# A change to a kernel

A Trainium2 kernel in raw Bass. Each change is traced through the code before it is run; then its result is given, and at the end why.

## The inputs

The reference program's inputs, by name, type and shape:

~~~text
x: float32 [625, 1024]
src: int32 [10000]
dst: int32 [10000]
L0_gnn_W: float32 [1024, 1024]
L0_gnn_b: float32 [1024]
L0_ffn_lin0_w: float32 [1024, 1024]
L0_ffn_lin0_b: float32 [1024]
L0_ffn_swi1_w1: float32 [1024, 1024]
L0_ffn_swi1_b1: float32 [1024]
L0_ffn_swi1_w2: float32 [1024, 1024]
L0_ffn_swi1_b2: float32 [1024]
L0_ffn_gate_w: float32 [8, 1024]
L0_ffn_exp_w1: float32 [8, 1024, 1024]
L0_ffn_exp_w3: float32 [8, 1024, 1024]
L0_ffn_exp_w2: float32 [8, 1024, 1024]
L0_ffn_sh_w1: float32 [1024, 2048]
L0_ffn_sh_w3: float32 [1024, 2048]
L0_ffn_sh_w2: float32 [2048, 1024]
L0_ffn_lin1_w: float32 [1024, 1024]
L0_ffn_lin1_b: float32 [1024]
L0_ffn_swi2_w1: float32 [1024, 1024]
L0_ffn_swi2_b1: float32 [1024]
L0_ffn_swi2_w2: float32 [1024, 1024]
L0_ffn_swi2_b2: float32 [1024]
~~~

## The kernel

This version passes the check below. Parts that the changes do not touch are left out, as marked.

~~~python
import concourse.bass as bass
from concourse import mybir
from contextlib import ExitStack
T = 625
D = 1024
EDGES = 10000
EXPERTS = 8
TOP = 4
P = 128
KC = D // P
TT = 125
NT = T // TT
HT = 314
TP = 2 * HT
EC = EDGES // TT
GROUPS = (32, 32, 16)
CAP = 344
SLOT_TILES = [(0, P), (P, P), (2 * P, CAP - 2 * P)]
RING = 4
OV_SLOTS = P
OV_ROUNDS = -(-(T - CAP) // OV_SLOTS)
OV_ALL = OV_ROUNDS * OV_SLOTS
UNITS_UP = 2 * KC
UNITS_EXPERT = 3 * KC
U_GNN = 0
U_LIN0 = U_GNN + KC
U_SWI1 = U_LIN0 + KC
U_SHA = U_SWI1 + UNITS_UP
U_EXP = U_SHA + UNITS_EXPERT
U_SHB = U_EXP + EXPERTS * UNITS_EXPERT
U_LIN1 = U_SHB + UNITS_EXPERT
U_SWI2 = U_LIN1 + KC
UNITS = U_SWI2 + UNITS_UP
B_LIN0, B_S1A, B_S1B, B_LIN1, B_S2A, B_S2B = range(6)
def build(nc, x, src, dst, gnn_b, biases, gate, stream, out):
    f32 = mybir.dt.float32
    f32r = mybir.dt.float32r
    f16 = mybir.dt.float16
    bf16 = mybir.dt.bfloat16
    i32 = mybir.dt.int32
    u32 = mybir.dt.uint32
    ALU = mybir.AluOpType
    ACT = mybir.ActivationFunctionType
    AX = mybir.AxisListType
    h_rows_dram = nc.dram_tensor("h_rows_dram", (T, D), f32).ap()
    y_dram = nc.dram_tensor("y_dram", (EXPERTS * CAP, D), f32).ap()
    ov_dram = nc.dram_tensor("ov_dram", (EXPERTS * OV_ALL, D), f32).ap()
    x1_dram = nc.dram_tensor("x1_dram", (T, D), f32).ap()
    ctx = ExitStack()
    with ctx:
        def sb(name, shape, dt):
            return ctx.enter_context(nc.sbuf_tensor(name, shape, dt))
        def sem(name):
            return ctx.enter_context(nc.semaphore(name))
# ... lines 55 to 59 left out
        yrow = sb("yrow", [P, 3, D], f32)
        raw = sb("raw", [P, RING, D], f32)
        w_hi = sb("w_hi", [P, RING, D], f32r)
        w_lo = sb("w_lo", [P, RING, D], f32r)
        silu = sb("silu", [P, TP], f32)
        prod = sb("prod", [P, 2, TP], f32)
        ident = sb("ident", [P, P], f32)
        bias = sb("bias", [P, 6, KC], f32)
        stats = sb("stats", [P, NT, KC, 6], f32)
        sums = sb("sums", [P, 3, NT], f32)
        mv = sb("mv", [P, NT, 2], f32)
        rstd = sb("rstd", [P, NT], f32)
        dis = sb("dis", [P, NT], f32)
        brow = sb("brow", [P, NT], f32)
        ones = sb("ones", [P, 2], f32)
        lg = sb("lg", [P, NT, EXPERTS], f32)
        score = sb("score", [P, NT, EXPERTS], f32)
        rank = sb("rank", [P, NT, EXPERTS], f32)
        mask = sb("mask", [P, NT, EXPERTS], f32)
        mask16 = sb("mask16", [P, NT, EXPERTS], f16)
        slot = sb("slot", [P, NT, EXPERTS], f32)
        ykey = sb("ykey", [P, NT, EXPERTS], f32)
        pick = sb("pick", [P, NT, EXPERTS], f32)
        col1 = sb("col1", [P, NT], f32)
        top_row = sb("top_row", [P, TOP, NT], f32)
        top_idx = sb("top_idx", [P, TOP, NT], u32)
        top_w = sb("top_w", [P, TOP, NT], f32)
        used = sb("used", [P, EXPERTS], f32)
        most = sb("most", [P, 1], f32)
        most_i = sb("most_i", [P, 1], i32)
        ov_idx = sb("ov_idx", [P, TOP, NT], u32)
        ov_w = sb("ov_w", [P, TOP, NT], f32)
        tok_id = sb("tok_id", [P, NT], f16)
        slot_tok = sb("slot_tok", [P, EXPERTS * 3], u32)
        now_tok = sb("now_tok", [P, 3], u32)
        acc = ctx.enter_context(nc.psum_tensor("acc", [P, 8, 512], f32))
        TPB = 4
        def hl(t, n, w):
            return [t[:, s, 0:n * w].rearrange("p (k w) -> p k w", w=w) for s in range(2)]
        a_hi, a_lo = hl(act_a, KC, TP)
        b_hi, b_lo = hl(act_b, KC, TP)
        e_hi, e_lo = hl(act_x, KC, CAP)
        g_hi, g_lo = hl(act_b, KC, CAP)
        xs_hi, xs_lo = hl(act_a, NT, D)
        c_hi, c_lo = hl(act_x, NT, TP)
        counts = gath[:, 0:NT * TP].rearrange("p (i w) -> p i w", w=TP)
        grow = gath[:, 0:3 * D].rearrange("p (s d) -> p s d", d=D)
        gate_raw = gath[:, 0:D]
        gate_hi = act_x[:, 0, 0:D]
        gate_lo = act_x[:, 1, 0:D]
        logits_t = gath[0:EXPERTS, D:D + TP]
        yr = yrow[:, :, :].rearrange("p s d -> p (s d)")
        scratch16 = yr.bitcast(bf16)
        OHR = 4
        oh_dst = scratch16[:, 0:OHR * 626].rearrange("p (s w) -> p s w", w=626)
        oh_src = scratch16[:, OHR * 626:OHR * 626 + OHR * HT].rearrange("p (s w) -> p s w", w=HT)
        onehot = yr.bitcast(f16)[:, 0:2 * NT * CAP].rearrange("p (e i c) -> p e i c", e=2, i=NT)
        iota = yr.bitcast(f16)[:, 3776:3776 + TP]
        tri = yr.bitcast(f16)[:, 4416:4416 + TT]
        full16 = yr.bitcast(f16)[:, 4544:4544 + P]
        lower = yr[:, 2336:2336 + 64].rearrange("p (e j) -> p e j", j=EXPERTS)
        cmp_gt = yr[:, 2400:2400 + 320].rearrange("p (i e j) -> p i e j", i=NT, e=EXPERTS)
        cmp_eq = yr[:, 2720:2720 + 320].rearrange("p (i e j) -> p i e j", i=NT, e=EXPERTS)
        pw = prod[:, :, :].rearrange("p s w -> p (s w)")
        dst_f = pw[:, 0:EC]
        src_f = pw[:, EC:2 * EC]
        src_m = pw[:, 2 * EC:3 * EC]
        src_v = pw[:, 3 * EC:4 * EC]
        idx_i = pw[:, 4 * EC:6 * EC].bitcast(i32)
        upper_i = silu[:, 0:HT].bitcast(i32)
        lower_c = silu[:, HT:2 * HT]
        zeros = pw[:, 800:800 + HT // 2].bitcast(bf16)
        gnn_bb = yr[:, 0:D]
        def acc_dense(s):
            return acc[:, 2 * s:2 * s + 2, 0:HT]
        def halves(t):
            return t.rearrange("p (h n) -> p h n", h=2)
        def back_slot(k):
            return grow[0:TT, k, :] if k < 3 else yrow[0:TT, 0, :]
        def sum_slot(i):
            return yrow[0:TT, 1 + i % 2, :]
        def count_bank(g, i):
            return (NT * g + i) % 8
        def ysum(m):
            return rows[:, :, :].rearrange("p i d -> p (i d)")[:, m * TP:(m + 1) * TP]
        raw_loaded = [sem(f"raw_loaded{s}") for s in range(RING)]
        hi_split = sem("hi_split")
        lo_split = sem("lo_split")
        unit_done = sem("unit_done")
        const_ready = sem("const_ready")
        ident_zero = sem("ident_zero")
        tri_set = sem("tri_set")
        idx_loaded = sem("idx_loaded")
        x_loaded = sem("x_loaded")
        small_loaded = sem("small_loaded")
        onehot_ready = sem("onehot_ready")
        onehot_used = sem("onehot_used")
        counts_done = sem("counts_done")
        counts_read = sem("counts_read")
        banks_read = sem("banks_read")
        gnn_b_loaded = sem("gnn_b_loaded")
# ... lines 161 to 190 left out
        dve_chain = sem("dve_chain")
        chain = [dve_chain, 0]
        out_saved = sem("out_saved")
        class Stage:
            def __init__(self, name, base):
                self.base = base
                self.silu = sem(name + "_silu")
                self.prod = sem(name + "_prod")
                self.hi = sem(name + "_hi")
                self.lo = sem(name + "_lo")
# ... lines 201 to 223 left out
        routed = sem("routed")
# ... lines 225 to 249 left out
        OVS = RING - 1
# ... lines 251 to 277 left out
        def fullest(eng):
            eng.wait_ge(routed, 1)
            return eng.value_load(most_i[0:1, 0:1], min_val=0, max_val=T)
        block = ctx.enter_context(nc.Block())
        @block.sync
        def _(sp):
            sp.dma_start(idx_i[0:TT, 0:EC], dst).then_inc(idx_loaded, 16)
            sp.dma_start(idx_i[0:TT, EC:2 * EC], src).then_inc(idx_loaded, 16)
            sp.dma_start(rows[0:TT, :, :], x.rearrange("(i p) d -> p i d", p=TT)).then_inc(x_loaded, 16)
            for s in range(RING):
# ... lines 288 to 296 left out
        def arrived(eng, u, off):
            s = off % RING
            if isinstance(u, int):
                eng.wait_ge(raw_loaded[s], 16 * ((u + off) // RING + 1))
                if u + off >= RING:
                    eng.wait_ge(unit_done, u + off - RING + 1)
            else:
                eng.wait_ge(raw_loaded[s], u * (16 // RING) + 16 * (off // RING + 1))
                eng.wait_ge(unit_done, u + (off - RING + 1))
            return s
        def split_hi(u, off):
            s = arrived(nc.scalar, u, off)
            nc.scalar.activation(w_hi[:, s, :], raw[:, s, :], ACT.Copy).then_inc(hi_split, 1)
        def split_lo(u, off):
            s = arrived(nc.gpsimd, u, off)
            if isinstance(u, int):
                nc.gpsimd.wait_ge(hi_split, u + off + 1)
            else:
                nc.gpsimd.wait_ge(hi_split, u + (off + 1))
            nc.gpsimd.tensor_tensor(w_lo[:, s, :], raw[:, s, :], w_hi[:, s, :].bitcast(f32),
                                    ALU.subtract).then_inc(lo_split, 1)
        @block.gpsimd
        def _(pool):
            pool.iota(iota[:, :], [[1, TP]], base=0, channel_multiplier=0,
                      allow_small_or_imprecise_dtypes=True).then_inc(const_ready, 1)
            pool.iota(tok_id[:, :], [[TT, NT]], base=0, channel_multiplier=1,
                      allow_small_or_imprecise_dtypes=True).then_inc(const_ready, 1)
            pool.memset(zeros[:, :], 0.0).then_inc(const_ready, 1)
            pool.memset(ones[:, :], 1.0).then_inc(const_ready, 1)
            pool.memset(ident[:, :], 0.0).then_inc(ident_zero, 1)
            pool.wait_ge(ident_zero, 1)
            pool.affine_select(out=ident[:, :], in_=ident[:, :], compare_op=ALU.not_equal, fill=1.0, base=0,
# ... lines 329 to 335 left out
            pool.memset(tri[0:TT, :], 1.0).then_inc(tri_set, 1)
            pool.memset(full16[:, :], 1.0).then_inc(tri_set, 1)
            pool.memset(lower[:, :, :], 1.0).then_inc(tri_set, 1)
            pool.wait_ge(tri_set, 3)
# ... lines 340 to 346 left out
            def gather(e):
                pool.tensor_copy(now_tok[:, :], slot_tok[:, bass.ds(3 * e, 3)]).then_inc(now_ready, 1)
                pool.wait_ge(h_saved, 16)
                pool.wait_ge(now_ready, e + 1)
                pool.sem_inc(gather_go, 1)
                for n, (c0, cn) in enumerate(SLOT_TILES):
                    pool.indirect_dma_start(out=grow[0:cn, n, :], out_offset=None, in_=h_rows_dram,
                                            in_offset=bass.IndirectOffsetOnAxis(ap=now_tok[0:cn, n:n + 1], axis=0)
                                            ).then_inc(gathered, 16)
            for j in range(UNITS_EXPERT):
                if j == 12:
                    pool.wait_ge(routed, 1)
                    pool.wait_ge(tok_copied, 1)
                    pool.wait_ge(ln_tp, 2 * NT)
# ... lines 361 to 363 left out
            def save_y(e):
                pool.wait_ge(y_copied, e * KC + KC)
                pool.sem_inc(save_go, 1)
                for n, (c0, cn) in enumerate(SLOT_TILES):
                    pool.dma_start(y_dram[bass.ds(e * CAP + c0, cn), :],
                                   yrow[0:cn, n, :]).then_inc(y_saved, 16)
# ... lines 370 to 383 left out
            with pool.If(fullest(pool) > CAP):
                pool.wait_ge(y_saved, 16 * 3 * EXPERTS)
                pool.wait_ge(xe_tp, EXPERTS * KC)
                pool.iota(ov_iota, [[1, OV_ALL]], base=CAP, channel_multiplier=0,
                          allow_small_or_imprecise_dtypes=True).then_inc(ov_ready, 1)
                with pool.Fori(0, OV_ROUNDS) as c:
                    with pool.Fori(0, EXPERTS) as e:
# ... lines 391 to 428 left out
        def _(act):
# ... lines 430 to 447 left out
            for i in range(NT):
                act.wait_ge(counts_read, i + 1)
                act.activation(c_hi[0:TT, i, :], counts[0:TT, i, :], ACT.Copy).then_inc(counts_hi, 1)
            act.dma_start(gnn_bb[0:TT, :], gnn_b.partition_broadcast(TT)).then_inc(gnn_b_loaded, 16)
            act.wait_ge(deg_done, 1)
# ... lines 453 to 481 left out
            def linear_hi(st, o_hi, b):
                for m in range(KC):
                    split_hi(st.base, m + 3)
                    act.wait_ge(unit_done, st.base + m + 1)
                    act.activation(halves(o_hi[:, m, :]), acc_dense(m % 2), ACT.Identity,
                                   bias=bias[:, b, m:m + 1]).then_inc(st.hi, 1)
            def gated_pair(st, m, o_hi, b, last=False):
                if st.base + 2 * m + 3 < UNITS:
                    split_hi(st.base, 2 * m + 3)
                act.wait_ge(unit_done, st.base + 2 * m + 1)
                if m >= 1:
                    act.wait_ge(st.prod, m)
                kw = {} if b is None else {"bias": bias[:, b, m:m + 1]}
                act.activation(halves(silu[:, :]), acc_dense(0), ACT.Silu, **kw).then_inc(st.silu, 1)
                if st.base + 2 * m + 4 < UNITS:
                    split_hi(st.base, 2 * m + 4)
# ... lines 498 to 512 left out
            def expert_in_hi(e, m):
                act.wait_ge(xe_tp, e * KC + (m + 1))
                act.activation(e_hi[:, m, :], acc[:, TPB + 2 + m % 2, 0:CAP], ACT.Copy).then_inc(xe_hi, 1)
            for m in range(KC):
                split_hi(U_SHA + UNITS_UP, m + 3)
                act.wait_ge(unit_done, U_SHA + UNITS_UP + m + 1)
                if m == 0:
                    act.wait_ge(h_saved, 16)
                act.activation(halves(ysum(m)), acc_dense(m % 2), ACT.Copy).then_inc(sha_y, 1)
                expert_in_hi(0, m)
            def expert(e, nxt):
                base = e * UNITS_EXPERT + U_EXP
                for m in range(KC):
                    split_hi(base, 2 * m + 3)
                    act.wait_ge(unit_done, base + (2 * m + 1))
                    if m >= 1:
                        act.wait_ge(exp.prod, e * KC + m)
                    act.activation(silu[:, 0:CAP], acc[:, 2 * m % 4, 0:CAP], ACT.Silu).then_inc(exp.silu, 1)
                    split_hi(base, 2 * m + 4)
                    act.wait_ge(exp.prod, e * KC + (m + 1))
                    act.activation(g_hi[:, m, :], prod[:, m % 2, 0:CAP], ACT.Copy).then_inc(exp.hi, 1)
                for m in range(KC):
                    split_hi(base, UNITS_UP + m + 3)
                    act.wait_ge(unit_done, base + (UNITS_UP + m + 1))
                    if m >= 2:
                        act.wait_ge(y_tp, e * KC + (m - 1))
                    act.activation(prod[:, m % 2, 0:CAP], acc[:, m % 4, 0:CAP], ACT.Copy).then_inc(yt_copied, 1)
                    if nxt:
                        expert_in_hi(e + 1, m)
# ... lines 542 to 544 left out
            with act.If(fullest(act) > CAP):
                act.wait_ge(y_tp, EXPERTS * KC)
                with act.Fori(0, OV_ROUNDS) as c:
                    with act.Fori(0, EXPERTS) as e:
                        n = c * EXPERTS + e
                        def load_unit(j, count):
                            act.dma_start(ov_raw, stream[bass.ds(e * UNITS_EXPERT + U_EXP + j, 1), :, :]
                                          .rearrange("u p n -> (u p) n")).then_inc(ov_loaded, 16)
                            act.wait_ge(ov_loaded, count * 16 + 16)
                            act.activation(w_hi[:, OVS, :], ov_raw, ACT.Copy).then_inc(ov_hi, 1)
                            act.wait_ge(ov_unit, count + 1)
# ... lines 556 to 560 left out
                        with act.Fori(0, KC) as m:
                            load_unit(m * 2, n * UNITS_EXPERT + m * 2)
                            load_unit(m * 2 + 1, n * UNITS_EXPERT + m * 2 + 1)
                            act.activation(silu[:, 0:OV_SLOTS], acc[:, 0, 0:OV_SLOTS], ACT.Silu).then_inc(ov_silu, 1)
                            act.wait_ge(ov_prod, n * KC + m + 1)
                            act.activation(g_hi[:, bass.ds(m, 1), 0:OV_SLOTS].rearrange("p m t -> p (m t)"),
# ... lines 567 to 592 left out
        def _(dve):
            def link(ins):
                chain[1] += 1
                ins.then_inc(chain[0], 1)
                dve.wait_ge(chain[0], chain[1])
            dve.wait_ge(idx_loaded, 32)
            dve.tensor_copy(dst_f[0:TT, :], idx_i[0:TT, 0:EC])
            link(dve.tensor_copy(src_f[0:TT, :], idx_i[0:TT, EC:2 * EC]))
            link(dve.tensor_scalar(src_v[0:TT, :], src_f[0:TT, :], float(HT), None, ALU.is_ge))
            link(dve.scalar_tensor_tensor(out=src_m[0:TT, :], in0=src_v[0:TT, :], scalar=-float(HT),
                                          in1=src_f[0:TT, :], op0=ALU.mult, op1=ALU.add))
            link(dve.tensor_scalar(src_v[0:TT, :], src_v[0:TT, :], 4095.0, 1.0, ALU.mult, ALU.add))
            dve.wait_ge(const_ready, 6)
            def onehots(j, s):
                dve.tensor_scalar(oh_dst[0:TT, s, 0:T], iota[0:TT, 0:T], dst_f[0:TT, j], None, ALU.is_equal)
                dve.tensor_scalar(oh_src[0:TT, s, :], iota[0:TT, 0:HT], src_m[0:TT, j], src_v[0:TT, j],
                                  ALU.is_equal, ALU.mult).then_inc(onehot_ready, 1)
            def iteration(it):
                for s in range(OHR):
                    if isinstance(it, int):
                        if it >= 1:
                            dve.wait_ge(onehot_used, it * OHR + s + 1 - OHR)
                        onehots(slice(it * OHR + s, it * OHR + s + 1), s)
                    else:
                        dve.wait_ge(onehot_used, it * OHR + (s + 1 - OHR))
                        onehots(bass.ds(it * OHR + s, 1), s)
            def decode(g, i):
                if i == 0:
                    dve.wait_ge(counts_done, g + 1)
                v = acc[0:TT, count_bank(g, i), 0:HT]
                low, high = counts[0:TT, i, 0:HT], counts[0:TT, i, HT:TP]
                link(dve.tensor_scalar(upper_i[0:TT, :], v, 1.0 / 4096, -0.5 + 2.0 ** -13, ALU.mult, ALU.add))
                if g == 0:
                    dve.scalar_tensor_tensor(out=low, in0=upper_i[0:TT, :], scalar=-4096.0, in1=v,
                                             op0=ALU.mult, op1=ALU.add).then_inc(banks_read, 1)
                    link(dve.tensor_copy(high, upper_i[0:TT, :]))
                else:
                    dve.scalar_tensor_tensor(out=lower_c[0:TT, :], in0=upper_i[0:TT, :], scalar=-4096.0,
                                             in1=v, op0=ALU.mult, op1=ALU.add).then_inc(banks_read, 1)
                    dve.wait_ge(banks_read, NT * g + i + 1)
                    dve.tensor_tensor(low, low, lower_c[0:TT, :], ALU.add)
                    link(dve.tensor_tensor(high, high, upper_i[0:TT, :], ALU.add))
                if g == len(GROUPS) - 1:
                    own = counts[0:TT, i, i * TT:(i + 1) * TT]
                    dve.tensor_tensor(own, own, ident[0:TT, 0:TT], ALU.add).then_inc(counts_read, 1)
            iteration(0)
            with dve.Fori(1, GROUPS[0] // OHR) as it:
                iteration(it)
            at = GROUPS[0] // OHR
            for g in range(1, len(GROUPS)):
                iteration(at)
                decode(g - 1, 0)
                decode(g - 1, 1)
                for i in range(2, NT):
                    iteration(at + i - 1)
                    decode(g - 1, i)
                done, at = at + NT - 1, at + GROUPS[g] // OHR
                if g == 1:
                    dve.wait_ge(squares_ready, 1)
                    dve.tensor_scalar(mv[0:TT, :, 1], sums[0:TT, 1, :], 1.0 / D, 1e-5, ALU.mult,
                                      ALU.add).then_inc(var_ready, 1)
                if done < at:
                    with dve.Fori(done, at) as it:
                        iteration(it)
                if g == 1:
                    dve.wait_ge(root_ready, 1)
                    link(dve.reciprocal(rstd[0:TT, :], rstd[0:TT, :]))
                    dve.tensor_tensor(sums[0:TT, 2, :], sums[0:TT, 0, :], rstd[0:TT, :],
                                      ALU.mult).then_inc(shift_ready, 1)
            for i in range(NT):
                decode(len(GROUPS) - 1, i)
            for i in range(NT):
                dve.wait_ge(counts_hi, i + 1)
                dve.tensor_tensor(c_lo[0:TT, i, :], counts[0:TT, i, :], c_hi[0:TT, i, :].bitcast(f32),
                                  ALU.subtract).then_inc(counts_lo, 1)
            dve.wait_ge(deg_root, 1)
# ... lines 669 to 693 left out
            def tp_tokens(pair, i):
                b = TPB + 2 * pair + (i == 4)
                return acc[0:TT, b, (i % 4) * P:(i % 4) * P + P]
            last_stat = [None]
            def block_stats(m):
                dve.wait_ge(gnn_x1, m + 1)
                for i in range(NT):
                    last_stat[0] = dve.bn_stats(stats[0:TT, i, m, :], rows[0:TT, i, m * P:(m + 1) * P])
# ... lines 702 to 714 left out
            link(a)
            dve.tensor_scalar(mv[0:TT, :, 1], mv[0:TT, :, 1], 1e-5, None, ALU.add).then_inc(ln_var, 1)
            dve.wait_ge(ln_root, 1)
            link(dve.reciprocal(rstd[0:TT, :], rstd[0:TT, :]))
            def ln_low(i):
                for q in range(2):
                    dve.wait_ge(ln_hi, 2 * i + q + 1)
                    o = slice(4 * q, 4 * q + 4), slice(i * TT, (i + 1) * TT)
                    dve.tensor_tensor(a_lo[:, o[0], o[1]],
                                      acc[:, TPB + (2 * i + q) % 4, 0:4 * TT].rearrange("p (k t) -> p k t", k=4),
                                      a_hi[:, o[0], o[1]].bitcast(f32), ALU.subtract).then_inc(ln_lo, 1)
            for i in range(NT):
                if i >= 3:
                    dve.wait_ge(ln_tp, 2 * (i - 2))
                dve.tensor_scalar(grow[0:TT, i % 3, :], rows[0:TT, i, :], mv[0:TT, i, 0:1], rstd[0:TT, i:i + 1],
                                  ALU.subtract, ALU.mult).then_inc(ln_rows, 1)
                if i >= 1:
                    ln_low(i - 1)
            ln_low(NT - 1)
            def linear_lo(st, o_hi, o_lo, b):
                for m in range(KC):
                    dve.wait_ge(st.hi, m + 1)
                    dve.scalar_tensor_tensor(out=halves(o_lo[:, m, :]), in0=acc_dense(m % 2),
                                             scalar=bias[:, b, m:m + 1], in1=halves(o_hi[:, m, :].bitcast(f32)),
                                             op0=ALU.add, op1=ALU.subtract).then_inc(st.lo, 1)
            def gated_pair(st, m, o_hi, o_lo, b, tp=None):
                dve.wait_ge(unit_done, st.base + 2 * m + 2)
                dve.wait_ge(st.silu, m + 1)
                if tp is not None and m >= 2:
                    dve.wait_ge(tp, m - 1)
                if b is None:
                    dve.tensor_tensor(halves(prod[:, m % 2, :]), acc_dense(1), halves(silu[:, :]),
                                      ALU.mult).then_inc(st.prod, 1)
                else:
                    dve.scalar_tensor_tensor(out=halves(prod[:, m % 2, :]), in0=acc_dense(1),
                                             scalar=bias[:, b, m:m + 1], in1=halves(silu[:, :]),
                                             op0=ALU.add, op1=ALU.mult).then_inc(st.prod, 1)
                if o_lo is not None:
                    dve.wait_ge(st.hi, m + 1)
# ... lines 754 to 758 left out
            def h_rows(m):
                dve.wait_ge(h_tp, m + 1)
                if m == 0:
                    dve.wait_ge(x1_saved, 16)
                dve.tensor_copy(rows[0:TT, 0:4, m * P:(m + 1) * P],
                                acc[0:TT, TPB + 2 * (m % 2), :].rearrange("p (i d) -> p i d", d=P))
                dve.tensor_copy(rows[0:TT, 4, m * P:(m + 1) * P], tp_tokens(m % 2, 4)).then_inc(h_copied, 1)
# ... lines 766 to 770 left out
            def bc(ap, axis):
                return ap.unsqueeze(axis)
            def route_scores():
# ... lines 774 to 778 left out
                dve.wait_ge(exped, 1)
                link(dve.tensor_reduce(col1[0:TT, :], score[0:TT, :, :], AX.X, ALU.add))
                link(dve.reciprocal(col1[0:TT, :], col1[0:TT, :]))
                link(dve.tensor_tensor(score[0:TT, :, :], score[0:TT, :, :],
                                       col1[0:TT, :].unsqueeze(2).to_broadcast([TT, NT, EXPERTS]), ALU.mult))
                sj = score[0:TT, :, :].unsqueeze(2).to_broadcast([TT, NT, EXPERTS, EXPERTS])
                se = score[0:TT, :, :].unsqueeze(3).to_broadcast([TT, NT, EXPERTS, EXPERTS])
                dve.wait_ge(tri_set, 5)
                dve.tensor_tensor(cmp_gt[0:TT], sj, se, ALU.is_gt)
                link(dve.tensor_tensor(cmp_eq[0:TT], sj, se, ALU.is_equal))
                link(dve.tensor_tensor(cmp_eq[0:TT], cmp_eq[0:TT],
                                       lower[0:TT].unsqueeze(1).to_broadcast([TT, NT, EXPERTS, EXPERTS]), ALU.mult))
                link(dve.tensor_tensor(cmp_gt[0:TT], cmp_gt[0:TT], cmp_eq[0:TT], ALU.add))
                link(dve.tensor_reduce(rank[0:TT, :, :], cmp_gt[0:TT], AX.X, ALU.add))
                dve.tensor_scalar(mask[0:TT, :, :], rank[0:TT, :, :], float(TOP), None, ALU.is_lt)
                dve.tensor_scalar(mask16[0:TT, :, :], rank[0:TT, :, :], float(TOP), None,
                                  ALU.is_lt).then_inc(mask_ready, 1)
            def picks(rows_of, weights_of, to_rows, to_weights):
                for k in range(TOP):
                    for what, to in ((rows_of, to_rows), (weights_of, to_weights)):
                        link(dve.scalar_tensor_tensor(out=pick[0:TT, :, :], in0=rank[0:TT, :, :], scalar=float(k),
                                                      in1=what[0:TT, :, :], op0=ALU.is_equal, op1=ALU.mult))
                        link(dve.tensor_reduce(to[0:TT, k, :], pick[0:TT, :, :], AX.X, ALU.add))
            def route_slots():
                dve.wait_ge(slots_done, 1)
                pos = acc[0:TT, TPB + 1, 0:NT * EXPERTS].rearrange("p (i e) -> p i e", e=EXPERTS)
                tot = acc[0:TT, TPB + 1, NT * EXPERTS:(NT + 1) * EXPERTS]
                link(dve.tensor_reduce(most[0:TT, :], tot, AX.X, ALU.max))
                link(dve.tensor_copy(most_i[0:TT, :], most[0:TT, :]))
                link(dve.scalar_tensor_tensor(out=slot[0:TT, :, :], in0=pos, scalar=1.0, in1=mask[0:TT, :, :],
                                              op0=ALU.add, op1=ALU.mult))
                link(dve.tensor_scalar(slot[0:TT, :, :], slot[0:TT, :, :], -1.0, None, ALU.add))
                link(dve.tensor_tensor(score[0:TT, :, :], score[0:TT, :, :], mask[0:TT, :, :], ALU.mult))
                link(dve.tensor_reduce(col1[0:TT, :], score[0:TT, :, :], AX.X, ALU.add))
                link(dve.reciprocal(col1[0:TT, :], col1[0:TT, :]))
                link(dve.tensor_tensor(score[0:TT, :, :], score[0:TT, :, :],
                                       col1[0:TT, :].unsqueeze(2).to_broadcast([TT, NT, EXPERTS]), ALU.mult))
                link(dve.scalar_tensor_tensor(out=lg[0:TT, :, :], in0=pos, scalar=float(CAP), in1=score[0:TT, :, :],
                                              op0=ALU.is_lt, op1=ALU.mult))
                for e in range(EXPERTS):
                    last = dve.tensor_scalar(ykey[0:TT, :, e], pos[:, :, e], float(CAP - 1), float(e * CAP),
                                             ALU.min, ALU.add)
                link(last)
                picks(ykey, lg, top_row, top_w)
                dve.tensor_copy(top_idx[0:TT, :, :], top_row[0:TT, :, :]).then_inc(routed, 1)
            def slot_onehots(q):
                if q >= 1:
                    dve.wait_ge(tok_done, q)
                for e in range(2):
                    for i in range(NT):
                        last = dve.tensor_scalar(onehot[0:TT, e, i, :], iota[0:TT, 0:CAP],
                                                 slot[0:TT, i, 2 * q + e:2 * q + e + 1], None, ALU.is_equal)
                last.then_inc(oh_ready, 1)
            def token_lists(q):
                dve.wait_ge(tok_done, q + 1)
                for e in range(2):
                    t = acc[:, TPB + 2, 4 * e:4 * e + 3]
                    c = 3 * (2 * q + e)
                    dve.tensor_copy(slot_tok[:, c:c + 2], t[:, 0:2])
                    last = dve.tensor_copy(slot_tok[0:CAP - 2 * P, c + 2:c + 3], t[0:CAP - 2 * P, 2:3])
                last.then_inc(tok_copied, 1)
            for m in range(KC):
                gated_pair(sha, m, b_hi, b_lo, None)
                if m == 0:
                    dve.wait_ge(logits_summed, 1)
                    dve.tensor_copy(halves(logits_t), acc[0:EXPERTS, TPB:TPB + 2, 0:HT]).then_inc(logits_copied, 1)
                if m == 1:
                    route_scores()
# ... lines 847 to 853 left out
            def expert_in_lo(e, m):
                dve.wait_ge(xe_hi, e * KC + (m + 1))
                dve.tensor_tensor(e_lo[:, m, :], acc[:, TPB + 2 + m % 2, 0:CAP], e_hi[:, m, :].bitcast(f32),
                                  ALU.subtract).then_inc(xe_lo, 1)
            for m in range(KC):
                expert_in_lo(0, m)
            def y_rows(e, m):
                dve.wait_ge(y_tp, e * KC + (m + 1))
                b = acc[:, TPB + m % 2, :]
                cn = CAP - 2 * P
                dve.tensor_copy(yrow[:, 0:2, m * P:(m + 1) * P], b[:, 0:2 * P].rearrange("p (s d) -> p s d", d=P))
                dve.tensor_copy(yrow[0:cn, 2, m * P:(m + 1) * P], b[0:cn, 2 * P:3 * P]).then_inc(y_copied, 1)
            def expert(e, nxt, prev=True):
                base = e * UNITS_EXPERT + U_EXP
                for m in range(KC):
                    dve.wait_ge(unit_done, base + (2 * m + 2))
                    dve.wait_ge(exp.silu, e * KC + (m + 1))
                    dve.tensor_tensor(prod[:, m % 2, 0:CAP], acc[:, (2 * m + 1) % 4, 0:CAP], silu[:, 0:CAP],
                                      ALU.mult).then_inc(exp.prod, 1)
                    dve.wait_ge(exp.hi, e * KC + (m + 1))
                    dve.tensor_tensor(g_lo[:, m, :], prod[:, m % 2, 0:CAP], g_hi[:, m, :].bitcast(f32),
                                      ALU.subtract).then_inc(exp.lo, 1)
                if prev:
                    dve.wait_ge(y_saved, e * (16 * 3))
                for m in range(KC):
                    if m >= 1:
                        y_rows(e, m - 1)
                    if nxt:
                        expert_in_lo(e + 1, m)
                y_rows(e, KC - 1)
# ... lines 884 to 887 left out
            def add_back(i):
                for k in range(TOP):
                    dve.wait_ge(back[k], 16 * (i + 1))
                    w = top_w[0:TT, k, i:i + 1]
                    if k == 0:
                        if i >= 2:
                            dve.wait_ge(sum_tp, 2 * (i - 1))
                        dve.tensor_scalar(sum_slot(i), back_slot(k), w, None, ALU.mult).then_inc(back_used, 1)
                    else:
                        dve.wait_ge(back_used, TOP * i + k)
                        dve.scalar_tensor_tensor(out=sum_slot(i), in0=back_slot(k), scalar=w,
                                                 in1=sum_slot(i), op0=ALU.mult,
                                                 op1=ALU.add).then_inc(back_used, 1)
            ys = rows[:, :, :].rearrange("p i d -> p (i d)")[:, 0:KC * TP].rearrange("p (k t) -> p k t", t=TP)
            def add_tile(i):
                for q in range(2):
                    dve.wait_ge(sum_tp, 2 * i + q + 1)
                    add_to_sum(TPB + q, i, q, sum_used)
            def add_to_sum(bank, i, q, done):
                y = ys[:, 4 * q:4 * q + 4, i * TT:(i + 1) * TT]
                return dve.tensor_tensor(y, y, acc[:, bank, 0:4 * TT].rearrange("p (k t) -> p k t", t=TT),
                                         ALU.add).then_inc(done, 1)
            with dve.If(fullest(dve) > CAP):
                main_chain = chain[:]
                chain[:] = [ov_chain, 0]
                dve.wait_ge(ov_ready, 1)
                with dve.Fori(0, OV_ROUNDS) as c:
                    with dve.Fori(0, EXPERTS) as e:
                        n = c * EXPERTS + e
                        def low_part(count):
                            dve.wait_ge(ov_hi, count + 1)
                            dve.tensor_tensor(w_lo[:, OVS, :], ov_raw, w_hi[:, OVS, :].bitcast(f32),
                                              ALU.subtract).then_inc(ov_lo, 1)
# ... lines 921 to 933 left out
                        with dve.Fori(0, KC) as m:
# ... lines 935 to 938 left out
                            dve.tensor_tensor(prod[:, 0, 0:OV_SLOTS], acc[:, 1, 0:OV_SLOTS], silu[:, 0:OV_SLOTS],
                                              ALU.mult).then_inc(ov_prod, 1)
                            dve.wait_ge(ov_ghi, n * KC + m + 1)
                            at = [t[:, bass.ds(m, 1), 0:OV_SLOTS].rearrange("p m t -> p (m t)")
# ... lines 943 to 945 left out
                        with dve.Fori(0, KC) as m:
                            low_part(n * UNITS_EXPERT + m + UNITS_UP)
                            dve.wait_ge(ov_yx, n * KC + m + 1)
                            dve.tensor_copy(ov_out[:, bass.ds(m * P, P)], acc[:, TPB + 3, 0:P]).then_inc(ov_y, 1)
                for e in range(EXPERTS):
                    last = dve.tensor_scalar(ykey[0:TT, :, e], slot[0:TT, :, e], float(-CAP), 0.0, ALU.add, ALU.max)
# ... lines 952 to 959 left out
                for n in range(NT * TOP):
# ... lines 961 to 963 left out
                    if k == 0:
                        dve.tensor_scalar(ov_out[0:TT, :], ov_in[0:TT, :], w, None, ALU.mult).then_inc(ov_used, 1)
                    else:
                        dve.wait_ge(ov_used, n)
                        dve.scalar_tensor_tensor(out=ov_out[0:TT, :], in0=ov_in[0:TT, :], scalar=w,
                                                 in1=ov_out[0:TT, :], op0=ALU.mult, op1=ALU.add).then_inc(ov_used, 1)
                    if k == TOP - 1:
                        for q in range(2):
# ... lines 972 to 981 left out
            for m in range(KC):
                dve.wait_ge(unit_done, U_SHB + UNITS_UP + m + 1)
                if m == 0:
                    dve.wait_ge(sum_used, 2 * NT)
                dve.tensor_tensor(halves(prod[:, m % 2, :]), acc_dense(m % 2), halves(ysum(m)),
                                  ALU.add).then_inc(shb_sum, 1)
                dve.wait_ge(shb_dhi, m + 1)
                dve.tensor_tensor(a_lo[:, m, :], prod[:, m % 2, :], a_hi[:, m, :].bitcast(f32),
                                  ALU.subtract).then_inc(shb_dlo, 1)
            linear_lo(lin1, b_hi, b_lo, B_LIN1)
            def out_rows(m):
                dve.wait_ge(o_tp, m + 1)
                if m == 0:
                    dve.wait_ge(x1_back, 16)
                r = rows[0:TT, 0:4, m * P:(m + 1) * P]
                dve.tensor_tensor(r, acc[0:TT, TPB + 2 * (m % 2), :].rearrange("p (i d) -> p i d", d=P), r, ALU.add)
                r = rows[0:TT, 4, m * P:(m + 1) * P]
                dve.tensor_tensor(r, tp_tokens(m % 2, 4), r, ALU.add).then_inc(o_rows, 1)
            for m in range(KC):
                gated_pair(swi2, m, None, None, B_S2B, o_tp)
# ... lines 1002 to 1005 left out
        def _(pe):
# ... lines 1007 to 1025 left out
            def column_sums(bank, rhs, done):
                for r in range(NT):
                    for i in range(NT):
                        last = pe.matmul(acc[0:TT, bank, r:r + 1], counts[0:TT, i, r * TT:(r + 1) * TT], rhs(i),
                                         start=(i == 0), stop=(i == NT - 1))
                last.then_inc(done, 1)
            pe.wait_ge(counts_read, NT)
            column_sums(0, lambda i: ones[0:TT, 0:1], deg_done)
            pe.wait_ge(dis_ready, 1)
            column_sums(7, lambda i: dis[0:TT, i:i + 1], sums_done)
            def products(outs, hi, lo, x_hi, x_lo, first, last):
                for w, xs_ in ((hi, x_hi), (hi, x_lo), (lo, x_hi)):
                    for h, o in enumerate(outs):
                        ins = pe.matmul(o, w, xs_[h], start=(first and w is hi and xs_ is x_hi),
                                        stop=(last and w is lo))
                return ins
            for m in range(KC):
# ... lines 1043 to 1052 left out
                last.then_inc(z_done, 1)
            def unit(u, off, x_hi, x_lo, banks, width, ready=None):
                s = off % RING
                if isinstance(u, int):
                    pe.wait_ge(hi_split, u + off + 1)
                    pe.wait_ge(lo_split, u + off + 1)
                else:
                    pe.wait_ge(hi_split, u + (off + 1))
                    pe.wait_ge(lo_split, u + (off + 1))
                outs = [acc[:, b, 0:width] for b in banks]
                for k in range(KC):
                    if ready is not None:
                        ready(k)
                    xx = [[t[:, k, h * width:(h + 1) * width] for h in range(len(banks))] for t in (x_hi, x_lo)]
                    last = products(outs, w_hi[:, s, k * P:(k + 1) * P], w_lo[:, s, k * P:(k + 1) * P],
                                    xx[0], xx[1], k == 0, k == KC - 1)
                last.then_inc(unit_done, 1)
            def dense(u, off, x_hi, x_lo, ready=None):
                unit(u, off, x_hi, x_lo, (2 * (off % 2), 2 * (off % 2) + 1), HT, ready)
            def both(hi, lo):
                def ready(k):
                    pe.wait_ge(hi, k + 1)
                    pe.wait_ge(lo, k + 1)
                return ready
            def to_rows(src_t, pair, done):
                for i in range(NT):
                    b = TPB + 2 * pair + (i == 4)
                    last = pe.transpose(acc[0:TT, b, (i % 4) * P:(i % 4) * P + P],
                                        src_t[:, i * TT:(i + 1) * TT], ident[:, :])
                last.then_inc(done, 1)
            def gnn_turn(m):
                pe.wait_ge(gnn_copy, m + 1)
                if m >= 2:
                    pe.wait_ge(gnn_x1, m - 1)
                to_rows(prod[:, m % 2, :], m % 2, gnn_tp)
# ... lines 1088 to 1111 left out
            def linear(st, x_hi, x_lo, first_ready, freed):
                for m in range(KC):
                    if m >= 2:
                        pe.wait_ge(st.lo, m - 1)
                    elif m == 0:
                        freed()
                    dense(st.base, m, x_hi, x_lo, first_ready if m == 0 else None)
            def gated(st, x_hi, x_lo, first_ready, after=None, freed=None):
                for m in range(KC):
                    if m >= 1:
                        pe.wait_ge(st.silu, m)
                    elif freed is not None:
                        freed()
                    dense(st.base, 2 * m, x_hi, x_lo, first_ready if m == 0 else None)
                    if m >= 1:
                        pe.wait_ge(st.prod, m)
                    dense(st.base, 2 * m + 1, x_hi, x_lo)
                    if after is not None:
                        after(m)
# ... lines 1131 to 1134 left out
            def h_turn(m):
                pe.wait_ge(swi1.prod, m + 1)
                if m >= 2:
                    pe.wait_ge(h_copied, m - 1)
                to_rows(prod[:, m % 2, :], m % 2, h_tp)
# ... lines 1140 to 1179 left out
            def expert_in(e, m):
                if isinstance(e, int):
                    if m == 0:
                        pe.wait_ge(gathered, 16 * 3 * (e + 1))
                else:
                    if m == 0:
                        pe.wait_ge(gathered, e * (16 * 3) + 16 * 3)
                if m >= 2:
                    pe.wait_ge(xe_lo, e * KC + (m - 1))
                for n, (c0, cn) in enumerate(SLOT_TILES):
                    last = pe.transpose(acc[:, TPB + 2 + m % 2, c0:c0 + cn], grow[0:cn, n, m * P:(m + 1) * P],
                                        ident[0:cn, 0:cn])
                last.then_inc(xe_tp, 1)
            for m in range(KC):
                if m >= 2:
                    pe.wait_ge(sha_y, m - 1)
                elif m == 0:
                    pe.wait_ge(sha.silu, KC)
                else:
                    pe.wait_ge(sha.prod, KC)
                dense(U_SHA + UNITS_UP, m, b_hi, b_lo, both(sha.hi, sha.lo) if m == 0 else None)
                if m == 0:
                    pe.wait_ge(tok_copied, 4)
                expert_in(0, m)
            def turn_y(e, m):
                pe.wait_ge(yt_copied, e * KC + (m + 1))
                if m >= 2:
                    pe.wait_ge(y_copied, e * KC + (m - 1))
                for n, (c0, cn) in enumerate(SLOT_TILES):
                    last = pe.transpose(acc[0:cn, TPB + m % 2, n * P:(n + 1) * P], prod[:, m % 2, c0:c0 + cn],
                                        ident[:, :])
                last.then_inc(y_tp, 1)
            def expert(e, nxt):
                base = e * UNITS_EXPERT + U_EXP
                def in_ready(k):
                    pe.wait_ge(xe_hi, e * KC + (k + 1))
                    pe.wait_ge(xe_lo, e * KC + (k + 1))
                def hidden_ready(k):
                    pe.wait_ge(exp.hi, e * KC + (k + 1))
                    pe.wait_ge(exp.lo, e * KC + (k + 1))
                for j in range(UNITS_UP):
                    m = j // 2
                    if m >= 2:
                        pe.wait_ge(exp.silu if j % 2 == 0 else exp.prod, e * KC + (m - 1))
                    unit(base, j, e_hi, e_lo, (j % 4,), CAP, in_ready if j == 0 else None)
                for m in range(KC):
                    if m >= 4:
                        pe.wait_ge(yt_copied, e * KC + (m - 3))
                    elif m == 0:
                        pe.wait_ge(exp.silu, e * KC + KC)
                    elif m == 1:
                        pe.wait_ge(exp.prod, e * KC + KC)
                    unit(base, UNITS_UP + m, g_hi, g_lo, (m % 4,), CAP, hidden_ready if m == 0 else None)
                    if m >= 1:
                        turn_y(e, m - 1)
                    if nxt:
                        expert_in(e + 1, m)
                turn_y(e, KC - 1)
            pe.wait_ge(sha_y, KC)
            with pe.Fori(0, EXPERTS - 1) as e:
                expert(e, True)
            expert(EXPERTS - 1, False)
            def shb_extra(m):
                if 2 <= m < NT + 2:
                    i = m - 2
                    pe.wait_ge(back_used, TOP * (i + 1))
                    for q in range(2):
                        if i >= 1:
                            pe.wait_ge(sum_used, 2 * (i - 1) + q + 1)
                        elif q == 0:
                            pe.wait_ge(y_copied, EXPERTS * KC)
                        for k in range(4):
                            last = pe.transpose(acc[:, TPB + q, k * TT:(k + 1) * TT],
                                                sum_slot(i)[:, (4 * q + k) * P:(4 * q + k + 1) * P],
                                                ident[0:TT, 0:TT])
                        last.then_inc(sum_tp, 1)
            with pe.If(fullest(pe) > CAP):
                pe.wait_ge(y_copied, EXPERTS * KC)
                pe.wait_ge(yt_copied, EXPERTS * KC)
                def ov_products(count, bank, x_hi, x_lo):
                    pe.wait_ge(ov_lo, count + 1)
                    for k in range(KC):
                        last = products([acc[:, bank, 0:OV_SLOTS]], w_hi[:, OVS, k * P:(k + 1) * P],
                                        w_lo[:, OVS, k * P:(k + 1) * P], [x_hi[:, k, 0:OV_SLOTS]],
                                        [x_lo[:, k, 0:OV_SLOTS]], k == 0, k == KC - 1)
                    last.then_inc(ov_unit, 1)
                with pe.Fori(0, OV_ROUNDS) as c:
                    with pe.Fori(0, EXPERTS) as e:
                        n = c * EXPERTS + e
                        pe.wait_ge(ov_oh, n + 1)
# ... lines 1270 to 1282 left out
                        with pe.Fori(0, KC) as m:
                            pe.wait_ge(ov_glo, n * KC + KC)
                            ov_products(n * UNITS_EXPERT + m + UNITS_UP, 0, g_hi, g_lo)
                            pe.wait_ge(ov_yt, n * KC + m + 1)
                            pe.transpose(acc[:, TPB + 3, 0:P], prod[:, 1, 0:OV_SLOTS], ident[:, :]).then_inc(ov_yx, 1)
                for i in range(NT):
                    pe.wait_ge(ov_used, TOP * (i + 1))
# ... lines 1290 to 1300 left out
            for m in range(KC):
                if m >= 2:
                    pe.wait_ge(shb_sum, m - 1)
                elif m == 0:
                    pe.wait_ge(shb.silu, KC)
                else:
                    pe.wait_ge(shb.prod, KC)
                dense(U_SHB + UNITS_UP, m, b_hi, b_lo, both(shb.hi, shb.lo) if m == 0 else None)
            linear(lin1, a_hi, a_lo, both(shb_dhi, shb_dlo), lambda: pe.wait_ge(shb_sum, KC - 1))
            def o_turn(m):
                pe.wait_ge(swi2.prod, m + 1)
                if m >= 2:
                    pe.wait_ge(o_rows, m - 1)
                to_rows(prod[:, m % 2, :], m % 2, o_tp)
# ... lines 1315 to 1317 left out
def kernel(**inputs):
# ... lines 1319 to 1321 left out
    def units(w):
        w = np.asarray(w)
        return w.reshape(KC, P, -1, P).transpose(2, 1, 0, 3).reshape(-1, P, D)
    def pairs(a, b):
        return np.stack([units(a), units(b)], axis=1).reshape(-1, P, D)
# ... lines 1327 to 1350 left out
    aps = {n: nc.dram_tensor(n + "_dram", a.shape, mybir.dt.from_np(a.dtype), kind="ExternalInput").ap()
           for n, a in arrays.items()}
    out = nc.dram_tensor("out_dram", (T, D), mybir.dt.float32, kind="ExternalOutput").ap()
# ... lines 1354 to 1357 left out
~~~

## The check

Each version is built for the chip and then run in the instruction-level simulator with its race detector on. The run must end, and the outputs must be finite and agree with the reference within bounds. A version can fail by a data race, a semaphore race, a deadlock, NaN or inf, wrong values, a read of memory that it has not written, or a refusal by the build. The simulator fills memory that was never written with NaN and refuses most reads of bytes that still belong to an earlier tile.

## Change 1, to the kernel above

~~~diff
--- before.py
+++ after.py
@@ -15,6 +15,7 @@
 EC = EDGES // TT
 GROUPS = (32, 32, 16)
 CAP = 344
+WIDTHS = (CAP - 48, CAP - 32, CAP - 24, CAP - 16, CAP)
 SLOT_TILES = [(0, P), (P, P), (2 * P, CAP - 2 * P)]
 RING = 4
 OV_SLOTS = P
@@ -84,7 +85,7 @@
         top_row = sb("top_row", [P, TOP, NT], f32)
         top_idx = sb("top_idx", [P, TOP, NT], u32)
         top_w = sb("top_w", [P, TOP, NT], f32)
-        used = sb("used", [P, EXPERTS], f32)
+        used_i = sb("used_i", [P, EXPERTS], i32)
         most = sb("most", [P, 1], f32)
         most_i = sb("most_i", [P, 1], i32)
         ov_idx = sb("ov_idx", [P, TOP, NT], u32)
@@ -626,15 +627,18 @@
                     dve.scalar_tensor_tensor(out=low, in0=upper_i[0:TT, :], scalar=-4096.0, in1=v,
                                              op0=ALU.mult, op1=ALU.add).then_inc(banks_read, 1)
                     link(dve.tensor_copy(high, upper_i[0:TT, :]))
+                    own = counts[0:TT, i, i * TT:(i + 1) * TT]
+                    link(dve.tensor_tensor(own, own, ident[0:TT, 0:TT], ALU.add))
                 else:
                     dve.scalar_tensor_tensor(out=lower_c[0:TT, :], in0=upper_i[0:TT, :], scalar=-4096.0,
                                              in1=v, op0=ALU.mult, op1=ALU.add).then_inc(banks_read, 1)
                     dve.wait_ge(banks_read, NT * g + i + 1)
                     dve.tensor_tensor(low, low, lower_c[0:TT, :], ALU.add)
-                    link(dve.tensor_tensor(high, high, upper_i[0:TT, :], ALU.add))
-                if g == len(GROUPS) - 1:
-                    own = counts[0:TT, i, i * TT:(i + 1) * TT]
-                    dve.tensor_tensor(own, own, ident[0:TT, 0:TT], ALU.add).then_inc(counts_read, 1)
+                    last = dve.tensor_tensor(high, high, upper_i[0:TT, :], ALU.add)
+                    if g == len(GROUPS) - 1:
+                        last.then_inc(counts_read, 1)
+                    else:
+                        link(last)
             iteration(0)
             with dve.Fori(1, GROUPS[0] // OHR) as it:
                 iteration(it)
@@ -805,6 +809,7 @@
                 tot = acc[0:TT, TPB + 1, NT * EXPERTS:(NT + 1) * EXPERTS]
                 link(dve.tensor_reduce(most[0:TT, :], tot, AX.X, ALU.max))
                 link(dve.tensor_copy(most_i[0:TT, :], most[0:TT, :]))
+                dve.tensor_copy(used_i[0:TT, :], tot)
                 link(dve.scalar_tensor_tensor(out=slot[0:TT, :, :], in0=pos, scalar=1.0, in1=mask[0:TT, :, :],
                                               op0=ALU.add, op1=ALU.mult))
                 link(dve.tensor_scalar(slot[0:TT, :, :], slot[0:TT, :, :], -1.0, None, ALU.add))
@@ -1209,7 +1214,7 @@
                     last = pe.transpose(acc[0:cn, TPB + m % 2, n * P:(n + 1) * P], prod[:, m % 2, c0:c0 + cn],
                                         ident[:, :])
                 last.then_inc(y_tp, 1)
-            def expert(e, nxt):
+            def expert(e, nxt, width):
                 base = e * UNITS_EXPERT + U_EXP
                 def in_ready(k):
                     pe.wait_ge(xe_hi, e * KC + (k + 1))
@@ -1221,7 +1226,7 @@
                     m = j // 2
                     if m >= 2:
                         pe.wait_ge(exp.silu if j % 2 == 0 else exp.prod, e * KC + (m - 1))
-                    unit(base, j, e_hi, e_lo, (j % 4,), CAP, in_ready if j == 0 else None)
+                    unit(base, j, e_hi, e_lo, (j % 4,), width, in_ready if j == 0 else None)
                 for m in range(KC):
                     if m >= 4:
                         pe.wait_ge(yt_copied, e * KC + (m - 3))
@@ -1229,16 +1234,30 @@
                         pe.wait_ge(exp.silu, e * KC + KC)
                     elif m == 1:
                         pe.wait_ge(exp.prod, e * KC + KC)
-                    unit(base, UNITS_UP + m, g_hi, g_lo, (m % 4,), CAP, hidden_ready if m == 0 else None)
+                    unit(base, UNITS_UP + m, g_hi, g_lo, (m % 4,), width, hidden_ready if m == 0 else None)
                     if m >= 1:
                         turn_y(e, m - 1)
                     if nxt:
                         expert_in(e + 1, m)
                 turn_y(e, KC - 1)
+            def expert_of(e, nxt):
+                tokens = pe.value_load(used_i[0:1, bass.ds(e, 1)], min_val=0, max_val=T)
+                def choose(widths):
+                    if len(widths) == 1:
+                        expert(e, nxt, widths[0])
+                    else:
+                        with pe.If(tokens <= widths[0]):
+                            expert(e, nxt, widths[0])
+                        with pe.Else():
+                            choose(widths[1:])
+                choose(WIDTHS)
             pe.wait_ge(sha_y, KC)
+            for b in range(4):
+                pe.matmul(acc[:, b, 0:CAP], full16[0:TT, :], onehot[0:TT, 0, 0, :], start=True, stop=True)
+            pe.wait_ge(routed, 1)
             with pe.Fori(0, EXPERTS - 1) as e:
-                expert(e, True)
-            expert(EXPERTS - 1, False)
+                expert_of(e, True)
+            expert_of(EXPERTS - 1, False)
             def shb_extra(m):
                 if 2 <= m < NT + 2:
                     i = m - 2
~~~

### Trace

1. The hunks, in order.
- `WIDTHS` = (296, 312, 320, 328, 344), a new constant.
- `used` (f32) becomes `used_i` (i32), still [128, 8].
- `decode`: the identity add on `own` moves from the last group to group 0, under `link`. `counts_read` moves onto the `high` add of the last group.
- `route_slots`: new `dve.tensor_copy(used_i[0:TT, :], tot)`, reading PSUM bank TPB+1 = 5.
- PE `expert` gains `width`, passed to both `unit` calls on banks 0 to 3.
- New `expert_of`: `value_load` of `used_i`, then nested `pe.If`/`pe.Else`.
- Four new matmuls into `acc[:, b, 0:CAP]`, b = 0..3, reading `full16` and `onehot` (views of `yrow`), then `pe.wait_ge(routed, 1)`.

2. Renamed buffer. No printed line uses `used`. Parts of the file are left out, so nothing more is claimed.

3. `decode`, group 0. `own` covers columns i·125..(i+1)·125, with HT = 314. For i=0 it is 0..125, inside `low`. For i=2 it is 250..375, in both halves. For i=4 it is 500..625, inside `high`.
Does the add read `low` before its write has landed? `low` is written by the `scalar_tensor_tensor` that increments `banks_read`, and group 0 has no wait on that semaphore. The next instruction is `link(dve.tensor_copy(high, ...))`, whose completion DVE waits for before the add. The Trainium skill, "VectorE: DVE Perf Modes", warns that a same-engine read-after-write is unsafe back to back, and says that a semaphore or one intervening DVE op removes the hazard. Both lie between the write and the add. `ident` is ready through `dve.wait_ge(const_ready, 6)`, whose last increments are in left-out lines, and its old reader had no further printed wait on DVE. The sum is unchanged, since 1 is added to the diagonal once per tile i.

4. `decode`, last group (g=2). `counts_read` still rises once per i, to 5, matching `pe.wait_ge(counts_read, NT)` and `act.wait_ge(counts_read, i + 1)`. It now fires on the `high` add, issued after the `low` add on the in-order DVE queue.
The removed `link` also guarded the scratch. `decode(2, i+1)` writes `upper_i` right after the `high` add of tile i reads it, with no wait. This is a write after a read on one queue, and the writer follows the reader through the pipeline. `lower_c` is rewritten only after the `link` on the `upper_i` write. A strict detector might flag `upper_i`, so it is a possible fault. `chain[1]` is counted at trace time, so fewer links leave it consistent.

5. `used_i`. It is written on partitions 0..124 from an f32 PSUM source to an i32 SBUF output, the same conversion as `most_i`, with one PSUM input. `dve.wait_ge(slots_done, 1)` precedes it. The next instruction is linked, and `routed` is incremented at the end of `route_slots`. PE executes `pe.wait_ge(routed, 1)` before `value_load(used_i[0:1, bass.ds(e, 1)])`, for e = 0..7, inside 8 columns. The read is ordered after the write.

6. Branches. Every arm runs `expert(e, nxt, ·)` with the same waits and increments: 24 on `unit_done`, 8 on `y_tp`, 8 on `xe_tp` when `nxt`. For e=0, `unit_done` goes from U_EXP = 56 to 80, and for e=7 from 224 to 248 = U_SHB. The counts agree with ACT and DVE whichever arm is taken. The expert code is emitted five times, twice over, and the Trainium skill does not say whether this nesting is limited.

7. Narrow width. ACT and DVE still read `acc[:, ·, 0:CAP]`. Columns width..343 hold old data, which the filler matmuls are there to define: earlier dense units wrote only 0:314. With `tokens <= width`, those columns belong to unused slots, and `ykey` points at `min(pos, 343)` with real picks below `tokens`. Finite filler values would suffice, so the filler's inputs decide.

8. PSUM side of the filler. Both operands are f16 with K = 125, M = 128, N = 344 ≤ 512. ACT reads banks 0..3 through `acc_dense(m % 2)` and increments `sha_y`. `pe.wait_ge(sha_y, KC)` stands directly before the loop, so all eight reads are complete. The next readers wait on `unit_done` ≥ 57. No bank conflict arises here.

9. SBUF side of the filler, bytes. `onehot` is f16 elements 0..3440 of `yrow` (2·5·344). `onehot[0:TT, 0, 0, :]` is bytes 0..688. `full16` is elements 4544..4672, bytes 9088..9344, in `yrow[:, 2, 224:288]`. The last writer of `onehot` is `slot_onehots(3)`. PE has passed `pe.wait_ge(tok_copied, 4)`, and `token_lists(3)` waits for `tok_done` ≥ 4, which follows PE's use of those one-hots. The printed waits place the write before the read. `full16` comes from the Pool memset behind `tri_set`. Its other PE uses are in the left-out `sha_extra`. The values are 0 or 1, so the filler is at most 125.

10. Who overwrites these bytes next? `y_rows(0, 0)` writes `yrow[:, 0:2, 0:128]` (bytes 0..512 of slot 0) after `dve.wait_ge(y_tp, 1)`. `y_tp` is incremented by a PE transpose in `turn_y(0, 0)`, issued long after the filler. The filler matmuls carry no increment. The Trainium skill, "PSUM — Partial Sum Buffer", states that matmuls start and complete in program order, so `y_tp` ≥ 1 implies the filler is complete. `y_rows(0, 1)` covers `full16` (columns 128..256, partitions 0..87) behind `y_tp` ≥ 2. Both writes are ordered after the reads.

11. Stale columns over the loop. Every group opens with `start=True`, which clears bits and leaves data. Columns past `width` keep filler or an earlier wider expert's result. They pass through Silu, the product, `g_hi`/`g_lo`, and `turn_y` into `yrow`. PSUM columns are rewritten only by matmuls. If expert A is narrow, its tail `g` columns are never multiplied, because the down units use the same `width`. No growth feeds back, and all values stay finite. Tokens beyond the count within `width` were computed the same way before. Clamped picks at slot 343 occur only for `pos` above 343, and an expert that full takes width 344.

12. Weighing. No fault is certain on the printed lines. The possible ones: a builder limit on the nested branches or the dynamic `value_load`; the unguarded `upper_i` rewrite in step 4; the `low` read in step 3, closed by the `link` on `high`. The riskiest new access is the filler's read of `onehot` and `full16` inside `yrow`, closed by `pe.wait_ge(tok_copied, 4)` before it and `dve.wait_ge(y_tp, e * KC + (m + 1))` after it. The version is expected to pass, with a same-engine race report as the main alternative.

Verdict before the run: it passes the check (chance of passing: 57 in 100).

### Result

The version failed with a data race.

~~~text
RaceCondition: Single-core race (core 0)
WRITE(silu) without proper synchronization with prior op READ(silu) which is DVE instruction #212, but this WRITE is only synchronized with DVE instructions through #210.
Prior Instruction I-2814 : DVE TensorTensor out=[dt.float32@gath_set+314:[[3140, 125], [1, 314]]] in=[dt.float32@gath_set+314:[[3140, 125], [1, 314]], dt.int32@silu_set:[[628, 125], [1, 314]]] op=AluOpType.add  update:S[counts_read]++1
Current Instruction I-2815 : DVE TensorScalarPtr out=[dt.int32@silu_set:[[628, 125], [1, 314]]] in=[dt.float32@acc_set+1536:[[4096, 125], [1, 314]], 0.000244140625, -0.4998779296875] op0=AluOpType.mult reverse0=False op1=AluOpType.add reverse1=False apply_transpose=False is_tensor_scalar_addr=False is_scalar_tensor_tensor=False is_tensor_tensor_scan=False negate_second_output=False  update:S[dve_chain]++1
~~~

## Trying a fix

Step 4 names this fault: I-2814 is the last group's `high` add, #212, reading `upper_i`, a view of `silu`; I-2815 is the next tile's `upper_i` rewrite, synchronized only through #210. A repair must make DVE wait for that add's `counts_read` increment.

~~~diff
--- before.py
+++ after.py
@@ -638,4 +638,5 @@
                     if g == len(GROUPS) - 1:
                         last.then_inc(counts_read, 1)
+                        dve.wait_ge(counts_read, i + 1)
                     else:
                         link(last)
~~~

The `high` add of tile i raises `counts_read` to i + 1, so the new wait ends when that add has completed, before the next `upper_i` write. The increment precedes its wait in program order, so no cycle arises, and the totals seen by PE and ACT stay the same. The remaining risk lies in later parts that the race hid: the `value_load`, the nested branches and the filler matmuls. Their printed waits look sufficient. Chance of passing: 84 in 100.

The patched version passed the check.

The run confirms that waiting for the `high` add clears the race, and the check reports no second fault; the patched version was not run on a chip. The patch cures the fault. After tile 4 the wait protects no `upper_i` write. A wait on `counts_read` just before the next rewrite of `upper_i` would also serve. The sentence that a repair must wait for that increment is too strict: a `link` on the `high` add, with `counts_read` raised by a later instruction as before the change, would also order the pair.

## Why change 1 failed

The deciding rule comes from the message: a DVE write must be synchronized with an earlier DVE read of the same bytes, even though both are on the same engine. Before the change, `link(...)` stood round the `high` add in both groups that run it and gave that order.

The Trainium skill, "VectorE: DVE Perf Modes", measures stale data for a same-engine read-after-write; this pair is a write-after-read, so harm on a chip is unsettled (not run).

The trace in hindsight. Step 4 found the pair and named it a possible fault, but discounted it: "This is a write after a read on one queue, and the writer follows the reader through the pipeline." That took issue order as protection, which the race detector does not accept. After the change no wait stands between the `high` add and the next `upper_i` write on any of the four transitions, tiles 0→1 to 3→4. The gap exists on every schedule, so step 12 should have ranked it first, above the filler's reads that it called the riskiest new access, and forecast a data race.

Step 10 is inexact: `full16` spans columns 224..288, so on partitions 0..87 `y_rows(0, 1)` covers only 224..256 and `y_rows(0, 2)` the rest, both behind `y_tp`.

The other suspicions, the nested branches with `value_load` and the `low` read in group 0, remain in the patched version, and the check accepted them.

To carry over. When a change in raw Bass swaps a same-engine `link` for an increment that only other engines wait on, list every scratch buffer the unlinked instruction reads and find a semaphore wait or an explicit drain that covers that read before the buffer's next write. The race detector does not accept queue order in place of that wait.
